# A change to a kernel

A Trainium2 kernel in raw Bass. Each change is traced through the code before it is run; then its result is given, and at the end why.

## The inputs

From the reference program:

~~~python
kernel_name = 'mk_seq_preln_d1_jaxref_r4_a006e2'
~~~

The reference program's inputs, by name, type and shape:

~~~text
L0_attn_x: float32 [2, 2048, 256]
L0_attn_wq: float32 [256, 256]
L0_attn_bq: float32 [256]
L0_attn_wk: float32 [256, 256]
L0_attn_bk: float32 [256]
L0_attn_wv: float32 [256, 256]
L0_attn_bv: float32 [256]
L0_attn_wo: float32 [256, 256]
L0_attn_bo: float32 [256]
L0_attn_w3d: float32 [3, 256]
L0_attn_b3d: float32 [3]
L0_ffn_gate_w: float32 [8, 256]
L0_ffn_gate_bias: float32 [8]
L0_ffn_w1: float32 [8, 256, 256]
L0_ffn_w3: float32 [8, 256, 256]
L0_ffn_w2: float32 [8, 256, 256]
L0_ffn_sw1: float32 [512, 256]
L0_ffn_sw3: float32 [512, 256]
L0_ffn_sw2: float32 [256, 512]
~~~

## The kernel

This version passes the check below. Parts that the changes do not touch are left out, as marked.

~~~python
import concourse.bass as bass
from concourse import mybir
from contextlib import ExitStack
P = 128
NB, S, D = 2, 2048, 256
NT = NB * S // P
TB = S // P
GT = 4
GB = TB // GT
KC = D // P
NX, TOPK = 8, 2
XW = D + NX
PW = 4 + NX
MW = XW + PW
VW = 2 * XW + 2
TRI = sum(S - P * k for k in range(TB))
KR = 32
NR = P
ONE_Q, ONE_K = 27, 29
NQ = 4
N_H, N_LH, N_LL, N_FQ, N_POS = 2, 4, 7, 14, 15
N_ACT, N_DVE = 10, 2
N_P = TB - GT + 2
N_LO = 4
NE = 8
NG = NT // GT
NS = 512
MC = NS // P
NSLOT = NT * TOPK + NX - 1
N_CHOSEN = 19
RW = D + 6
MEAN, RSTD, FIRST, HOME, W1, DW = range(D, RW)
NYS = 4
H = 16
SCALE = 1.0 / (D // H) ** 0.5
EPS = 1e-5
# ... lines 37 to 41 left out
ALU = mybir.AluOpType
ACT = mybir.ActivationFunctionType
AX = mybir.AxisListType
def wide_tile(T, i):
    return flat(T[:, bass.ds(i, 1), 0:XW])
def flat(ap):
    return ap.rearrange("p a n -> p (a n)")
def tile_of(T, i):
    return flat(T[:, bass.ds(i, 1), 0:D])
def attention_and_experts(nc, x, wv, bv, woT, bo, w3dT, b3d, gateT, gate_bias, wT, sw13T, sw2T, out):
    x_v = x.rearrange("b (t p) d -> p (b t) d", p=P)
    out_v = out.rearrange("b (t p) d -> p (b t) d", p=P)
    xs = nc.dram_tensor("slots_in", (NSLOT * P, RW), f32, kind="Internal").ap()
    ys = nc.dram_tensor("token_out", ((TOPK * NT + NSLOT) * P, D), f32, kind="Internal").ap()
# ... lines 56 to 58 left out
    X = outer.enter_context(nc.sbuf_tensor("X", [P, NT, XW], f32))
    st1 = outer.enter_context(nc.sbuf_tensor("st1", [P, NT, 6], f32))
    mv1 = outer.enter_context(nc.sbuf_tensor("mv1", [P, NT, 2], f32))
    ident = outer.enter_context(nc.sbuf_tensor("ident", [P, P], f32))
    eps_col = outer.enter_context(nc.sbuf_tensor("eps_col", [P, 1], f32))
    std1 = outer.enter_context(nc.sbuf_tensor("std1", [P, NT], f32))
    rstd1 = outer.enter_context(nc.sbuf_tensor("rstd1", [P, NT], f32))
    table = outer.enter_context(nc.sbuf_tensor("table", [P, 1], f32))
    before = outer.enter_context(nc.sbuf_tensor("before", [P, P], bf16))
    ones_b = outer.enter_context(nc.sbuf_tensor("ones_b", [P, P], bf16))
    one8 = outer.enter_context(nc.sbuf_tensor("one8", [P, NX], f32))
    keep = outer.enter_context(nc.sbuf_tensor("keep", [P, NX, NT], f32))
    rank = outer.enter_context(nc.sbuf_tensor("rank", [P, NX], f32))
    tile_id = outer.enter_context(nc.sbuf_tensor("tile_id", [P, NSLOT], f32))
    with ExitStack() as first:
        XT_hi = first.enter_context(nc.sbuf_tensor("XT_hi", [P, 2, KC, GT * P], f32r))
        XT_lo = first.enter_context(nc.sbuf_tensor("XT_lo", [P, 2, KC, GT * P], f32r))
    with ExitStack() as first:
        QT = first.enter_context(nc.sbuf_tensor("QT", [P, S], f32r))
        KTh = first.enter_context(nc.sbuf_tensor("KTh", [P, S], f32r))
        KTl = first.enter_context(nc.sbuf_tensor("KTl", [P, S], f32r))
    def whole_and_low(name, shape):
        with nc.sbuf_tensor(name + "_raw", shape, f32) as raw:
            pass
        return raw, outer.enter_context(nc.sbuf_tensor(name + "_lo", shape, f32r))
    sw13_hi = outer.enter_context(nc.sbuf_tensor("sw13_hi", [P, KC, 2 * NS], f32r))
    sw13_raw, sw13_lo = whole_and_low("sw13", [P, KC, 2 * NS])
    sw2_hi = outer.enter_context(nc.sbuf_tensor("sw2_hi", [P, MC, D], f32r))
    sw2_raw, sw2_lo = whole_and_low("sw2", [P, MC, D])
    with ExitStack() as first:
        XN = first.enter_context(nc.sbuf_tensor("XN2", [P, 2, GT, D], f32))
        XT2_hi = first.enter_context(nc.sbuf_tensor("XT2_hi", [P, 2, KC, GT * P], f32r))
        XT2_lo = first.enter_context(nc.sbuf_tensor("XT2_lo", [P, 2, KC, GT * P], f32r))
    with ExitStack() as ctx:
        def sb(name, shape, dt=f32):
            return ctx.enter_context(nc.sbuf_tensor(name, shape, dt))
        def sem(name):
            return ctx.enter_context(nc.semaphore(name))
        E = sb("E", [P, TRI])
        w3_raw = sb("w3_raw", [P, KC, PW])
        mean_of = sb("mean_of", [P, P])
# ... lines 100 to 106 left out
        shift = sb("shift", [P, XW])
        w3_sq = sb("w3_sq", [P, KC, 3])
        reach = sb("reach", [P, 3])
# ... lines 110 to 118 left out
        VO = sb("VO", [P, TB, VW], f32r)
# ... lines 120 to 131 left out
        with ExitStack() as first:
            def early(name, shape):
                return first.enter_context(nc.sbuf_tensor(name, shape, f32))
            wv_raw = early("wv_raw", [P, KC, D])
            woT_raw = early("woT_raw", [P, KC, D])
            FQ = early("FQ", [P, TB, P // KR, KR])
            FK = early("FK", [P, TB, P // KR, KR])
            wo_raw = early("wo_raw", [P, KC, D])
            bv_all = early("bv_all", [P, 2, KC, P])
            WoG = early("WoG", [P, KC, NX])
        E_hi = sb("E_hi", [P, NE, 512], f32r)
        E_lo = sb("E_lo", [P, NE, 512], f32r)
        bank = [ctx.enter_context(nc.psum_tensor(f"a_bank{i}", [P, 512], f32)) for i in range(8)]
        T_ps, V_ps = (bank[4:6], bank[6:8]), bank[0:4]
        M_ps = bank[0:2]
        c_ps, g_ps = bank[2][:, 0:D], bank[2][:, D:XW]
        w3_ps, reach_ps = bank[3][:, 0:PW], bank[3][:, PW:PW + 3]
        wo_ps, wog_ps = bank[6], bank[7][:, 0:KC * NX]
        P_ps = bank[4][:, 0:GT * PW].rearrange("p (t c) -> p t c", t=GT)
        F_ps = bank[4:8]
        O_ps = (bank[4:8], bank[0:4])
        Q_ps = bank[0:4]
        N_ps = bank[4:6]
        s_x = [sem(f"s_x_group{g}") for g in range(GB)]
        s_zero = sem("s_zero")
        s_wv = sem("s_wv")
        s_wo = sem("s_wo")
# ... lines 159 to 185 left out
        s_cps = sem("s_cps")
        s_bv = sem("s_bv")
# ... lines 188 to 205 left out
        s_c = sem("s_c")
        s_w3q = sem("s_w3q")
        s_rps = sem("s_rps")
        s_reach = sem("s_reach")
# ... lines 210 to 226 left out
        s_x1 = sem("s_x1")
        block = ctx.enter_context(nc.Block())
        def off(kt):
            return sum(S - P * k for k in range(kt))
        def block_of(Q, kt):
            q0 = max(P * kt, GT * P * Q)
            w = GT * P * (Q + 1) - q0
            at = off(kt) + q0 - P * kt
            return E[:, at:at + w], q0, w
        blocks = [(Q, kt) for Q in range(GB) for kt in range(GT * Q + GT)]
        NBLK = len(blocks)
# ... lines 238 to 240 left out
        N_HI_POOL = blocks.index((halves[1][0], 0))
        AHEAD = 3
        N_STAT = NBLK - 6 - TB
        NROW = sum(GT * half[-1] + GT for half in halves)
        TURNS = [("Q", 0), ("K", 0), ("Q", 1), ("K", 1), ("Q", 2), ("Q", 3), ("K", 2), ("K", 3)]
        N_FIRST = 3
        BY_DVE = (0, 2)
        def copied_by_act(n):
            return sum(2 if TURNS[m][0] == "K" else 1 for m in range(n) if m not in BY_DVE)
        def copied_by_dve(n):
            return sum(m in BY_DVE for m in range(n))
        def columns(g):
            return slice(g * GT * P, (g + 1) * GT * P)
        def row_of(half, kt):
            q0, q1 = max(P * kt, GT * P * half[0]), GT * P * (half[-1] + 1)
            return E[:, off(kt) + q0 - P * kt:off(kt) + q1 - P * kt]
# ... lines 257 to 277 left out
        def _(pool):
            pool.memset(ident[:, :], 0.0).then_inc(s_const, 1)
            pool.memset(part[:, :], 0.0).then_inc(s_const, 1)
            pool.memset(eps_col[:, :], EPS).then_inc(s_const, 1)
            pool.memset(mean_of[:, :], 1.0 / D).then_inc(s_const, 1)
            pool.memset(w3_raw[:, :, 3:4], 0.0).then_inc(s_const, 1)
            pool.memset(one_zero[:, :, 0], 1.0).then_inc(s_const, 1)
            pool.memset(one_zero[:, :, 1], 0.0).then_inc(s_const, 1)
# ... lines 286 to 292 left out
            for b in range(NB):
# ... lines 294 to 299 left out
                if b == 0:
# ... lines 301 to 305 left out
                    for k in range(2):
                        pool.tensor_copy(bv_all[:, k, :, :], bv_col[:, k, :].unsqueeze(2).to_broadcast([P, KC, P]))\
                            .then_inc(s_bv, 1)
                def add_shift(tiles):
                    for t in tiles:
                        pool.tensor_tensor(tile_of(X, b * TB + t), tile_of(X, b * TB + t), shift[:, 0:D], ALU.add)\
                            .then_inc(s_xc, 1)
                def diagonal(kt):
                    blk = E[:, off(kt):off(kt) + P]
                    pool.wait_ge(s_e2, b * NBLK + sq_blocks.index((kt // GT, kt)) + 1 + NQ)
                    pool.affine_select(out=blk, in_=blk, compare_op=ALU.is_ge, fill=1.0e30, base=0,
                                       pattern=[[1, P]], channel_multiplier=-1).then_inc(s_diag, 1)
                    pool.wait_ge(s_diag, 2 * (b * TB + kt) + 1)
                    pool.affine_select(out=blk, in_=blk, compare_op=ALU.not_equal, fill=0.0, base=0,
                                       pattern=[[1, P]], channel_multiplier=-1).then_inc(s_diag, 1)
                def high_part(n):
                    blk, _, w = block_of(*blocks[n])
                    pool.wait_ge(s_exp, b * NBLK + n + 1)
                    pool.wait_ge(s_eb, b * NBLK + n + 1)
                    pool.tensor_copy(E_hi[:, n % NE, 0:w], blk).then_inc(s_eh, 1)
                half = GT * len(halves[0])
                if b == 0:
                    pool.wait_ge(s_c, 1)
                    pool.wait_ge(s_bo, 16)
                    pool.tensor_tensor(shift[:, 0:D], shift[:, 0:D], bo_all[:, :], ALU.add).then_inc(s_shift, 1)
                    pool.wait_ge(s_shift, 1)
                pool.wait_ge(s_st, TB * (b + 1))
                def group_shift(g):
                    pool.wait_ge(s_T, KC * ((b * GB + g) + 1))
                    add_shift(range(g * GT, g * GT + GT))
# ... lines 336 to 377 left out
        def _(act):
            act.dma_start(wv_raw[:, :, :], wv.rearrange("(c p) n -> p c n", c=KC)).then_inc(s_wv, 16)
            act.dma_start(woT_raw[:, :, :], woT.rearrange("(c p) n -> p c n", c=KC)).then_inc(s_wo, 16)
            act.dma_start(w3_raw[:, :, 0:3], w3dT.rearrange("(c p) n -> p c n", c=KC)).then_inc(s_w3, 16)
            act.dma_start(w3_raw[:, :, 4:PW], gateT.rearrange("(c p) n -> p c n", c=KC)).then_inc(s_w3, 16)
            for k, row in enumerate((bv, bo)):
                act.dma_start(bv_col[:, k, :], row.rearrange("(c p) -> p c", c=KC), allow_slow_non_contiguous=True)\
                   .then_inc(s_bcol, 16)
            act.dma_start(b3_all[:, :], b3d.rearrange("(a n) -> a n", a=1).to_broadcast([P, 3])).then_inc(s_b3, 16)
            act.dma_start(bo_all[:, :], bo.rearrange("(a n) -> a n", a=1).to_broadcast([P, D])).then_inc(s_bo, 16)
            act.wait_ge(s_const, 11)
            for b in range(NB):
                def deviation(g0, n):
                    tiles = slice(g0 * GT, (g0 + n) * GT)
                    act.wait_ge(s_mv, TB * b + (g0 + n) * GT)
                    act.activation(std[:, tiles], mv[:, tiles, 1], ACT.Sqrt, bias=eps_col[:, 0:1]).then_inc(s_std, n)
                def group_hi(g):
                    for c in range(KC):
                        act.wait_ge(s_T, KC * (b * GB + g) + c + 1)
                        act.activation(XT_hi[:, g % 2, c, :], T_ps[g % 2][c][:, :], ACT.Copy).then_inc(s_xth, 1)
                def value_hi(g, j):
                    t = g * GT + j
                    act.wait_ge(s_vps[j % 2], 2 * (b * GB + g) + j // 2 + 1)
                    if g < GB - 1:
                        act.activation(X[:, b * TB + t, D:XW], V_ps[j][:, XW + 4:MW], ACT.Copy)
                    act.activation(VO[:, t, 0:XW], V_ps[j][:, 0:XW], ACT.Copy, scale=rstd[:, t:t + 1])\
                       .then_inc(s_voh, 1)
                group_hi(0)
                if b == 0:
                    deviation(0, 1)
                    for c in range(KC):
                        act.wait_ge(s_Mps, c + 1)
                        act.activation(M_hi[:, c, 0:XW], M_ps[c][:, 0:XW], ACT.Copy).then_inc(s_chi, 1)
                    act.wait_ge(s_cps, 1)
                    act.activation(shift[:, :], bank[2][:, 0:XW], ACT.Copy).then_inc(s_c, 1)
                    act.wait_ge(s_rps, 1)
                    act.activation(reach[:, :], reach_ps, ACT.Sqrt, scale=float(D * D)).then_inc(s_reach, 1)
                else:
                    deviation(0, GB)
                for g in range(GB):
                    if g + 1 < GB:
                        group_hi(g + 1)
                        if b == 0:
                            deviation(g + 1, 1)
                    act.wait_ge(s_rstd, b * GB + g + 1)
                    if g < GB - 1:
                        for j in range(GT):
                            value_hi(g, j)
                def key_terms(at, n, src):
                    act.activation(FK[:, :, 1, at:at + 3 * n].rearrange("p t (a c) -> p t a c", a=n),
                                   terms[:, :, src:src + 3].unsqueeze(2).to_broadcast([P, TB, n, 3]),
                                   ACT.Copy, scale=-2.0).then_inc(s_fka, 1)
                act.wait_ge(s_fz, 4 * (b + 1))
                act.wait_ge(s_f, N_POS * b + N_H)
                act.activation(FK[:, :, 0, 0:3], terms[:, :, 0:3], ACT.Copy, scale=-2.0).then_inc(s_fka, 1)
                act.activation(FQ[:, :, 0, 0:3], terms[:, :, 0:3], ACT.Copy).then_inc(s_fka, 1)
                key_terms(3, 2, 0)
                value_hi(GB - 1, 0)
                act.wait_ge(s_pos, N_P * b + N_P - 1)
                act.activation(X[:, b * TB + TB - GT:b * TB + TB, D:XW], P_ps[:, :, 4:PW], ACT.Copy).then_inc(s_xg, 1)
                act.wait_ge(s_f, N_POS * b + N_LH)
                key_terms(9, 3, 3)
# ... lines 440 to 445 left out
                def turn_out(n):
                    kind, g = TURNS[n]
                    act.wait_ge(s_ft, len(TURNS) * b + n + 1)
                    if kind == "Q":
                        act.activation(QT[0:NR, columns(g)], F_ps[n % 4][0:NR, :], ACT.Copy).then_inc(s_fr, 1)
                    else:
                        act.activation(KTh[0:NR, columns(g)], F_ps[n % 4][0:NR, :], ACT.Copy,
                                       scale=part[0:NR, 0:1]).then_inc(s_fr, 1)
                        act.activation(KTl[0:NR, columns(g)], F_ps[n % 4][0:NR, :], ACT.Copy,
                                       scale=part[0:NR, 1:2]).then_inc(s_fr, 1)
                for n in range(N_FIRST):
                    if n not in BY_DVE:
                        turn_out(n)
                def high_part(n):
                    blk, _, w = block_of(*blocks[n])
                    act.wait_ge(s_exp, b * NBLK + n + 1)
                    act.wait_ge(s_eb, b * NBLK + n + 1)
                    act.activation(E_hi[:, n % NE, 0:w], blk, ACT.Copy).then_inc(s_eh_act, 1)
                rows = n = 0
                for half in halves:
                    for kt in range(GT * half[-1] + GT):
# ... lines 467 to 470 left out
                        act.wait_ge(s_diag, 2 * (b * TB + kt) + 2)
                        act.activation(row, row, ACT.Sqrt).then_inc(s_dist, 1)
                    rows += GT * half[-1] + GT
                    act.wait_ge(s_dist, b * NROW + rows)
                    for Q in half:
                        for kt in range(GT * Q + GT):
                            blk = block_of(Q, kt)[0]
                            act.activation(blk, blk, ACT.Exp, scale=-SCALE).then_inc(s_exp, 1)
                            if n - AHEAD >= N_HI_POOL:
                                high_part(n - AHEAD)
# ... lines 481 to 483 left out
            act.wait_ge(s_mv1, TB)
            act.activation(std1[:, 0:TB], mv1[:, 0:TB, 1], ACT.Sqrt, bias=eps_col[:, 0:1]).then_inc(s_std1, 1)
            for c in range(KC):
                act.wait_ge(s_t0, c + 1)
                act.activation(XT2_hi[:, 0, c, :], N_ps[c][:, :], ACT.Copy).then_inc(s_h0, 1)
        @block.vector
        def _(dve):
# ... lines 491 to 494 left out
            def statistics(b, t):
                if t < TB:
                    if t % GT == 0:
                        dve.wait_ge(s_x[t // GT], 16 * b + 16)
                    dve.bn_stats(st[:, t, :], tile_of(X, b * TB + t)).then_inc(s_st, 1)
                if t >= 1:
                    dve.wait_ge(s_st, b * TB + t)
                    dve.bn_aggr(mv[:, t - 1, :], st[:, t - 1, :]).then_inc(s_mv, 1)
            def first_statistics(g):
                for t in range(g * GT, g * GT + GT):
                    if t == g * GT:
                        dve.wait_ge(s_x[g], 16)
                    dve.bn_stats(st[:, t, :], tile_of(X, t)).then_inc(s_st, 1)
                for t in range(g * GT, g * GT + GT):
                    dve.wait_ge(s_st, t + 1)
                    dve.bn_aggr(mv[:, t, :], st[:, t, :]).then_inc(s_mv, 1)
            def over_std(b, g0, n):
                tiles = slice(g0 * GT, (g0 + n) * GT)
                dve.wait_ge(s_std, b * GB + g0 + n)
                dve.reciprocal(rstd[:, tiles], std[:, tiles]).then_inc(s_rstd, n)
            def aggregate(t):
                dve.wait_ge(s_st1, t + 1)
                dve.bn_aggr(mv1[:, t, :], st1[:, t, :]).then_inc(s_mv1, 1)
            def group_lo(b, g):
                for c in range(KC):
                    dve.wait_ge(s_xth, KC * (b * GB + g) + c + 1)
                    dve.tensor_tensor(XT_lo[:, g % 2, c, :], T_ps[g % 2][c][:, :],
                                      XT_hi[:, g % 2, c, :].bitcast(f32), ALU.subtract).then_inc(s_xtl, 1)
# ... lines 523 to 530 left out
            for c in range(KC):
                dve.wait_ge(s_wmv, c + 1)
                dve.tensor_scalar(wv_raw[:, c, :], wv_raw[:, c, :], wmv[:, c, 0:1], None, ALU.subtract)\
                   .then_inc(s_wc, 1)
            first_statistics(0)
            dve.wait_ge(s_wot, 1)
            dve.tensor_copy(flat(wo_raw), wo_ps[:, :]).then_inc(s_wor, 1)
            group_lo(0, 0)
            dve.wait_ge(s_w3m, 1)
            dve.tensor_tensor(w3_raw[:, :, :], w3_raw[:, :, :],
                              w3_ps.unsqueeze(1).to_broadcast([P, KC, PW]), ALU.subtract).then_inc(s_w3c, 1)
            dve.wait_ge(s_w3c, 1)
            dve.tensor_copy(M_hi[:, :, XW:MW], w3_raw[:, :, :]).then_inc(s_w3c, 1)
            dve.tensor_tensor(w3_sq[:, :, :], w3_raw[:, :, 0:3], w3_raw[:, :, 0:3], ALU.mult).then_inc(s_w3q, 1)
            dve.wait_ge(s_w3c, 2)
            dve.tensor_tensor(M_lo[:, :, XW:MW], w3_raw[:, :, :], M_hi[:, :, XW:MW].bitcast(f32), ALU.subtract)\
               .then_inc(s_M, 1)
            dve.wait_ge(s_wog, 1)
            dve.tensor_copy(flat(WoG), wog_ps).then_inc(s_wogr, 1)
            first_statistics(1)
            for c in range(KC):
                dve.wait_ge(s_chi, c + 1)
                dve.tensor_tensor(M_lo[:, c, 0:XW], M_ps[c][:, 0:XW], M_hi[:, c, 0:XW].bitcast(f32), ALU.subtract)\
                   .then_inc(s_M, 1)
            over_std(0, 0, 1)
            def scale_of_positions():
                dve.wait_ge(s_reach, 1)
                dve.wait_ge(s_b3, 16)
                dve.tensor_reduce(most[:, 0:1], reach[:, :], AX.X, ALU.max).then_inc(s_magic, 1)
                dve.tensor_reduce(most[:, 1:2], b3_all[:, :], AX.X, ALU.max, apply_absolute_value=True)\
                   .then_inc(s_magic, 1)
# ... lines 562 to 569 left out
            for b in range(NB):
                def value_lo(g, j):
                    t = g * GT + j
                    dve.wait_ge(s_voh, b * TB + t + 1)
                    dve.scalar_tensor_tensor(out=VO[:, t, XW + 2:VW], in0=V_ps[j][:, 0:XW], scalar=rstd[:, t:t + 1],
                                             in1=VO[:, t, 0:XW].bitcast(f32), op0=ALU.mult,
                                             op1=ALU.subtract).then_inc(s_vol, 1)
                for g in range(GB):
                    if b == 0 and 1 < g + 1 < GB:
                        first_statistics(g + 1)
                    if g + 1 < GB:
                        group_lo(b, g + 1)
                        if b == 0:
                            over_std(0, g + 1, 1)
                    if b == 0 and g == 0:
                        dve.wait_ge(s_b3, 16)
                    dve.wait_ge(s_rstd, b * GB + g + 1)
# ... lines 587 to 597 left out
                def put(ins):
                    step[0] += 1
                    ins.then_inc(s_f, 1)
                def after(n):
                    dve.wait_ge(s_f, N_POS * b + n)
# ... lines 603 to 653 left out
                def split_lo(n):
                    blk, _, w = block_of(*blocks[n])
                    if n < N_HI_POOL:
                        dve.wait_ge(s_eh, b * N_HI_POOL + n + 1)
                    else:
                        dve.wait_ge(s_eh_act, (b + 1) * (NBLK - N_HI_POOL) + n + 1 - NBLK)
                    dve.tensor_tensor(E_lo[:, n % NE, 0:w], blk, E_hi[:, n % NE, 0:w].bitcast(f32),
                                      ALU.subtract).then_inc(s_el, 1)
# ... lines 662 to 667 left out
                def finish(Q, j):
# ... lines 669 to 679 left out
                    dve.scalar_tensor_tensor(out=wide_tile(X, t), in0=O_ps[Q % 2][j][:, 0:XW], scalar=rden[:, j:j + 1],
                                             in1=wide_tile(X, t), op0=ALU.mult, op1=ALU.add).then_inc(s_x1, 1)
                    dve.wait_ge(s_x1, t + 1 + 2 * GT)
                    dve.bn_stats(st1[:, t, :], tile_of(X, t)).then_inc(s_st1, 1)
                dve.wait_ge(s_lgc, b + 1)
# ... lines 685 to 714 left out
        def _(pe):
            pe.sem_inc(s_eb, NE)
            pe.wait_ge(s_const, 11)
            def group_transpose(b, g):
                G = b * GB + g
                pe.wait_ge(s_x[g], 16 * b + 16)
                for c in range(KC):
                    pe.wait_ge(s_xtl, KC * G + c + 1)
                    for j in range(GT):
                        mm = pe.transpose(T_ps[g % 2][c][:, j * P:(j + 1) * P],
                                          X[:, G * GT + j, c * P:(c + 1) * P], ident[:, :])
                    mm.then_inc(s_T, 1)
            def positions(b):
                g = GB - 1
                G = b * GB + g
                pe.wait_ge(s_xtl, KC * G + 3 * KC)
                for j in range(GT):
                    tok = slice(j * P, (j + 1) * P)
                    for c in range(KC):
                        hi, lo = XT_hi[:, g % 2, c, tok], XT_lo[:, g % 2, c, tok]
                        pe.matmul(P_ps[:, j, :], hi, M_hi[:, c, XW:MW], start=(c == 0), stop=False)
                        pe.matmul(P_ps[:, j, :], hi, M_lo[:, c, XW:MW], start=False, stop=False)
                        mm = pe.matmul(P_ps[:, j, :], lo, M_hi[:, c, XW:MW], start=False, stop=(c == KC - 1))
                mm.then_inc(s_pps, 1)
            def values(b, g, tiles):
                G = b * GB + g
                pe.wait_ge(s_xtl, KC * G + 3 * KC)
                for j in tiles:
                    pe.wait_ge(s_vol, GT * G + j + 1)
                    if G == 0 and j == 2:
                        pe.wait_ge(s_c, 1)
                    if G == 0 and j == 3:
                        pe.wait_ge(s_reach, 1)
                    tok = slice(j * P, (j + 1) * P)
                    w = MW if g < GB - 1 else XW
                    out = V_ps[j][:, 0:w]
                    for c in range(KC):
                        hi, lo = XT_hi[:, g % 2, c, tok], XT_lo[:, g % 2, c, tok]
                        pe.matmul(out, hi, M_hi[:, c, 0:w], start=(c == 0), stop=False)
                        pe.matmul(out, hi, M_lo[:, c, 0:w], start=False, stop=False)
                        mm = pe.matmul(out, lo, M_hi[:, c, 0:w], start=False, stop=(c == KC - 1))
                    mm.then_inc(s_vps[j % 2], 1)
            group_transpose(0, 0)
            pe.wait_ge(s_wo, 16)
            for cn in range(KC):
                for cd in range(KC):
                    mm = pe.transpose(wo_ps[:, cn * D + cd * P:cn * D + (cd + 1) * P],
                                      woT_raw[:, cd, cn * P:(cn + 1) * P], ident[:, :])
            mm.then_inc(s_wot, 1)
            pe.wait_ge(s_wc, KC)
            def value_weights(ci):
                for cd in range(KC):
                    pe.matmul(M_ps[ci][:, 0:D], wv_raw[:, cd, ci * P:(ci + 1) * P], woT_raw[:, cd, :],
                              start=(cd == 0), stop=(cd == KC - 1))
            value_weights(0)
            pe.wait_ge(s_w3, 32)
            for c in range(KC):
                mm = pe.matmul(w3_ps, mean_of[:, :], w3_raw[:, c, :], start=(c == 0), stop=(c == KC - 1))
            mm.then_inc(s_w3m, 1)
            value_weights(1)
            pe.wait_ge(s_wor, 1)
            pe.wait_ge(s_w3c, 1)
            for cd in range(KC):
                for cn in range(KC):
                    mm = pe.matmul(wog_ps[:, cd * NX:(cd + 1) * NX], wo_raw[:, cn, cd * P:(cd + 1) * P],
                                   w3_raw[:, cn, 4:PW], start=(cn == 0), stop=(cn == KC - 1))
            mm.then_inc(s_wog, 1)
            pe.wait_ge(s_bv, 2)
            for cd in range(KC):
                pe.matmul(c_ps, bv_all[:, 0, cd, :], woT_raw[:, cd, :], start=(cd == 0), stop=(cd == KC - 1))
            pe.wait_ge(s_wogr, 1)
            for ci in range(KC):
                for cd in range(KC):
                    mm = pe.matmul(M_ps[ci][:, D:XW], wv_raw[:, cd, ci * P:(ci + 1) * P], WoG[:, cd, :],
                                   start=(cd == 0), stop=(cd == KC - 1))
                mm.then_inc(s_Mps, 1)
            for cd in range(KC):
                pe.matmul(g_ps, bv_all[:, 0, cd, :], WoG[:, cd, :], start=(cd == 0), stop=False)
            for cn in range(KC):
                mm = pe.matmul(g_ps, bv_all[:, 1, cn, :], w3_raw[:, cn, 4:PW], start=False, stop=(cn == KC - 1))
            mm.then_inc(s_cps, 1)
            for b in range(NB):
                for g in range(GB):
                    if b == 0:
                        if g + 1 < GB:
                            group_transpose(0, g + 1)
                        if g == 0:
                            pe.wait_ge(s_w3q, 1)
                            for c in range(KC):
                                mm = pe.matmul(reach_ps, mean_of[:, :], w3_sq[:, c, :],
                                               start=(c == 0), stop=(c == KC - 1))
                            mm.then_inc(s_rps, 1)
                            pe.wait_ge(s_M, 4)
                        if g == GB - 1:
                            positions(0)
                        values(0, g, range(GT))
                    elif g == 0:
                        group_transpose(b, 1)
                        pe.wait_ge(s_x1, b * TB + 2 * GT)
                        values(b, 0, range(GT))
                    else:
                        if g + 1 < GB:
                            group_transpose(b, g + 1)
                        else:
                            positions(b)
                        values(b, g, range(GT))
                def copied(n):
                    pe.wait_ge(s_fr, N_ACT * b + copied_by_act(n))
                    pe.wait_ge(s_frd, N_DVE * b + copied_by_dve(n))
                def turn(n):
                    kind, g = TURNS[n]
                    pe.wait_ge(s_f, N_POS * b + (N_FQ if kind == "Q" else N_POS))
                    pe.wait_ge(s_fka, 5 * b + 5)
                    if n >= 4:
                        copied(n - 3)
                    F = FQ if kind == "Q" else FK
                    for j in range(GT):
                        mm = pe.transpose(F_ps[n % 4][0:NR, j * P:(j + 1) * P],
                                          F[:, g * GT + j, :, :].rearrange("p a n -> p (a n)"), ident[:, :])
                    mm.then_inc(s_ft, 1)
# ... lines 835 to 838 left out
                for n, (Q, kt) in enumerate(sq_blocks):
# ... lines 840 to 845 left out
                    key = slice(kt * P, (kt + 1) * P)
                    pe.matmul(Q_ps[n % NQ][:, 0:w], KTh[0:NR, key], QT[0:NR, q0:q0 + w], start=True, stop=False)
                    pe.matmul(Q_ps[n % NQ][:, 0:w], KTl[0:NR, key], QT[0:NR, q0:q0 + w], start=False, stop=True)\
                      .then_inc(s_q, 1)
                    if Q == first - 1 and N_FIRST + kt < len(TURNS):
                        turn(N_FIRST + kt)
                for n, (Q, kt) in enumerate(blocks):
                    if b + 1 < NB and n == NBLK - 1:
                        pe.wait_ge(s_x1, b * TB + 2 * GT + GT * (GB - 1))
                        group_transpose(b + 1, 0)
                    if b + 1 == NB and n == NBLK - 3:
                        pe.wait_ge(s_x1, b * TB + 2 * GT + GT * (GB - 1))
                        pe.wait_ge(s_xn0, GT)
                        for c in range(KC):
# ... lines 860 to 867 left out
                    for qt in range(q0, GT * Q + GT):
                        j = qt - GT * Q
                        if kt == 0:
                            pe.wait_ge(s_x1, b * TB + GT * Q + j + 1)
                        cols = slice((qt - q0) * P, (qt - q0 + 1) * P)
                        pe.matmul(O_ps[Q % 2][j][:, 0:XW + 2], E_hi[:, n % NE, cols], VO[:, kt, 0:XW + 2],
# ... lines 874 to 881 left out
    with ExitStack() as ctx:
        def sb(name, shape, dt=f32):
            return ctx.enter_context(nc.sbuf_tensor(name, shape, dt))
        def sem(name):
            return ctx.enter_context(nc.semaphore(name))
        mv, std, rstd = mv1, std1, rstd1
        XT_hi, XT_lo = XT2_hi, XT2_lo
        with ExitStack() as first:
            first.enter_context(nc.sbuf_tensor("rows_turned", [P, 3, 2 * KC * GT * P], f32))
            sg = first.enter_context(nc.sbuf_tensor("sg", [P, 2, GT * P], f32))
            h_hi = first.enter_context(nc.sbuf_tensor("h_hi", [P, 2, GT * P], f32r))
            with nc.sbuf_tensor("hf", [P, 2, GT * P], f32) as hf:
                pass
            h_lo = first.enter_context(nc.sbuf_tensor("h_lo", [P, 2, GT * P], f32r))
        XS = sb("XS", [P, 4, RW])
        XSN = sb("XSN", [P, 2, D])
# ... lines 898 to 904 left out
        YS = sb("YS", [P, NYS, D])
# ... lines 906 to 932 left out
        with nc.sbuf_tensor("W_hi", [P, KC, NX, 3 * D], f32r) as W_hi:
            with nc.sbuf_tensor("W_raw", [P, KC, NX, 3 * D], f32) as W_raw:
                pass
            with nc.sbuf_tensor("W_lo", [P, KC, NX, 3 * D], f32r) as W_lo:
                pass
        YG = sb("YG", [P, NT, TOPK, D])
        sb("W_rest", [P, 2 * KC * NX * 3 * D - NT * TOPK * D])
        bank = [ctx.enter_context(nc.psum_tensor(f"bank{i}", [P, 512], f32)) for i in range(8)]
# ... lines 941 to 990 left out
        N_XTL = KC
        N_EARLY = 3
        HALF = 6
        def place(G):
            return G % 2 if G < HALF else (G - HALF) % 2
        def group_to_add(n):
            return {2: [0], 3: [1], 4: [2], 5: [3, 4], 6: [5], 7: [6]}.get(n - MC * HALF, [])
        def pairs_to_add(n):
            return {1: [0], 2: [1], 3: [2], 4: [3, 4], 5: [5], 6: [6], 7: [7]}.get(n - MC * HALF, [])
        def rows_back(v):
            return 16 * len(range(v, NSLOT, NYS))
# ... lines 1002 to 1034 left out
            def scatter(t, k):
                pool.indirect_dma_start(out=xs,
                                        out_offset=bass.IndirectOffsetOnAxis(ap=slot[k][:, t:t + 1], axis=0),
                                        in_=X[:, t, 0:RW], in_offset=None).then_inc(s_sc[t // GT], 16)
# ... lines 1039 to 1050 left out
            def meta_of(i):
                row = XS[:, i % 4, :]
                pool.wait_ge(s_xs[i % 4], 16 * (i // 4) + 16)
                pool.wait_ge(s_sel, 2 * i + 2)
                pool.tensor_tensor(home[:, i:i + 1], back[:, i:i + 1], row[:, HOME:HOME + 1], ALU.add).then_inc(s_meta, 1)
                pool.tensor_tensor(by_weight[:, i:i + 1], is_first[:, i:i + 1], row[:, DW:DW + 1], ALU.mult)\
                    .then_inc(s_meta, 1)
                pool.wait_ge(s_meta, 2 * i + 2)
                pool.tensor_copy(to_row[:, i:i + 1], home[:, i:i + 1]).then_inc(s_mt, 1)
                pool.tensor_tensor(by_weight[:, i:i + 1], by_weight[:, i:i + 1], row[:, W1:W1 + 1], ALU.add)\
                    .then_inc(s_mt, 1)
# ... lines 1062 to 1072 left out
        def _(act):
            act.sem_inc(s_ys, 2)
            act.sem_inc(s_xth, KC)
            act.activation(std[:, TB:NT], mv[:, TB:NT, 1], ACT.Sqrt, bias=eps_col[:, 0:1]).then_inc(s_std, 1)
            act.activation(table[:, :], eps_col[:, :], ACT.Exp)
            def group_hi(G):
                for c in range(KC):
                    act.wait_ge(s_T, KC * G + c + 1)
                    act.activation(XT_hi[:, place(G), c, :], T_ps[c][:, :], ACT.Copy).then_inc(s_xth, 1)
            def gate_silu(n):
                act.wait_ge(s_g, n + 1)
                if n >= 2:
                    act.wait_ge(s_hf, n - 1)
                act.activation(sg[:, n % 2, :], G_ps[n % 2][:, :], ACT.Silu).then_inc(s_sg, 1)
            def chunk_hi(n):
                act.wait_ge(s_hf, n + 1)
                if n >= 2:
                    act.wait_ge(s_hu, n - 1)
                act.activation(h_hi[:, n % 2, :], hf[:, n % 2, :], ACT.Copy).then_inc(s_hh, 1)
            def shared(groups):
                for G in groups:
                    for n in range(MC * G, MC * G + MC):
# ... lines 1095 to 1101 left out
                        if 0 <= w < KC * NX:
                            act.activation(W_hi[:, w % KC, w // KC, :], W_raw[:, w % KC, w // KC, :],
                                           ACT.Copy).then_inc(s_wrh, 1)
            act.wait_ge(s_r, 3)
            act.activation(tmp[:, :, :], logit[:, :, :], ACT.Exp).then_inc(s_ex, 1)
            shared(range(HALF))
            def hidden_hi(i, v):
                act.wait_ge(s_hT, i + 1)
                act.activation(hT_hi[:, v, :, :], HT_ps[v][:, 0:D].rearrange("p (c n) -> p c n", c=KC), ACT.Copy)\
                   .then_inc(s_hTh, 1)
            def silu(i, v):
                act.wait_ge(s_s1, i + 1)
                act.activation(sr[:, v, :], S_ps[v][:, 0:D], ACT.Silu).then_inc(s_sr, 1)
            def tokens_hi(i, v):
                act.wait_ge(s_xsT, i + 1)
                act.activation(XST_hi[:, v, :, :], XT_ps[v][:, 0:D].rearrange("p (c n) -> p c n", c=KC), ACT.Copy)\
                   .then_inc(s_xsh, 1)
            def output(i, v):
                act.wait_ge(s_s2, i + 1)
                act.wait_ge(s_mt, 2 * i + 2)
                if i >= NYS:
                    act.wait_ge(s_yst[i % NYS], 16 * (i // NYS))
                act.activation(YS[:, i % NYS, :], Y_ps[v][:, 0:D], ACT.Copy, scale=by_weight[:, i:i + 1])\
                   .then_inc(s_ys, 1)
# ... lines 1126 to 1139 left out
        def _(dve):
# ... lines 1141 to 1145 left out
            def normalised(out, t):
                return dve.tensor_scalar(out, tile_of(X, t), flat(mv[:, bass.ds(t, 1), 0:1]), rstd[:, bass.ds(t, 1)],
                                         ALU.subtract, ALU.mult)
            def group_xn(G):
                for j in range(GT):
                    normalised(XN[:, place(G), j, :], G * GT + j).then_inc(s_xn, 1)
            def group_lo(G):
                for c in range(KC):
                    dve.wait_ge(s_xth, KC * G + c + 1)
                    dve.tensor_tensor(XT_lo[:, place(G), c, :], T_ps[c][:, :], XT_hi[:, place(G), c, :].bitcast(f32),
                                      ALU.subtract).then_inc(s_xtl, 1)
            def hidden_whole(n):
                dve.wait_ge(s_sg, n + 1)
                dve.wait_ge(s_u, n + 1)
                if n >= 2:
                    dve.wait_ge(s_hu, n - 1)
                dve.tensor_tensor(hf[:, n % 2, :], U_ps[n % 2][:, :], sg[:, n % 2, :], ALU.mult).then_inc(s_hf, 1)
            def hidden_low(n):
                dve.wait_ge(s_hh, n + 1)
                dve.tensor_tensor(h_lo[:, n % 2, :], hf[:, n % 2, :], h_hi[:, n % 2, :].bitcast(f32),
                                  ALU.subtract).then_inc(s_hl, 1)
            step = [0]
            def done(ins):
                step[0] += 1
                ins.then_inc(s_r, 1)
                dve.wait_ge(s_r, step[0])
            def over_e(ap):
                return ap[:, :].unsqueeze(2).to_broadcast([P, NT, NX])
            def over_t(ap):
                return ap[:, :].unsqueeze(1).to_broadcast([P, NT, NX])
# ... lines 1176 to 1189 left out
            for k in range(TOPK):
# ... lines 1191 to 1199 left out
                if k + 1 < TOPK:
                    hidden_low(0)
                    dve.tensor_scalar(X[:, :, FIRST], red2[:, :], -1.0, float(NX), ALU.mult, ALU.add).then_inc(s_cols, 1)
                    dve.wait_ge(s_cols, 3)
                    done(dve.scalar_tensor_tensor(out=biased[:, :, :], in0=pick[k][:, :, :], scalar=-3.0e38,
# ... lines 1205 to 1236 left out
            def slot_experts():
                done(dve.tensor_tensor(passed[:, :, :], tile_id[:, :].unsqueeze(2).to_broadcast([P, NSLOT, NX]),
                                       ends[:, :].unsqueeze(1).to_broadcast([P, NSLOT, NX]), ALU.is_ge))
                done(dve.tensor_reduce(which[:, :], passed[:, :, :], AX.X, ALU.add))
                done(dve.tensor_scalar(expert[:, :], which[:, :], float(NX - 1), None, ALU.min))
                dve.sem_inc(s_slot, 1)
            def add_routed(g):
                dve.wait_ge(s_zf, 2 * g + 2)
                for h in range(0, GT, 2):
                    tiles = slice(g * GT + h, g * GT + h + 2)
                    dve.wait_ge(s_yy, g * 2 + h // 2 + 1)
                    dve.tensor_tensor(X[:, tiles, 0:D], X[:, tiles, 0:D], YG[:, tiles, 0, :], ALU.add)\
                       .then_inc(s_y, 2)
            def add_pairs(g):
                dve.wait_ge(s_yg[g], 16 * TOPK)
                for h in range(0, GT, 2):
                    tiles = slice(g * GT + h, g * GT + h + 2)
                    dve.tensor_tensor(YG[:, tiles, 0, :], YG[:, tiles, 0, :], YG[:, tiles, 1, :], ALU.add)\
                       .then_inc(s_yy, 1)
            def add_shared(G, z):
                if z == 0:
                    dve.wait_ge(s_z, G + 1)
                else:
                    dve.wait_ge(s_hu, MC * G + MC)
                dve.wait_ge(s_sc[G], 16 * TOPK * GT)
                xz = X[:, G * GT + 2 * z:G * GT + 2 * z + 2, 0:D]
                dve.tensor_tensor(xz, xz, Z_ps[z][:, :].rearrange("p (t n) -> p t n", t=2), ALU.add).then_inc(s_zf, 1)
# ... lines 1264 to 1293 left out
            def hidden_lo(i, v):
                dve.wait_ge(s_hTh, i + 1)
                dve.tensor_tensor(hT_lo[:, v, :, :], HT_ps[v][:, 0:D].rearrange("p (c n) -> p c n", c=KC),
                                  hT_hi[:, v, :, :].bitcast(f32), ALU.subtract).then_inc(s_hTl, 1)
            def hidden(i, v):
                dve.wait_ge(s_sr, i + 1)
                dve.tensor_tensor(hr[:, v, :], S_ps[v][:, D:2 * D], sr[:, v, :], ALU.mult).then_inc(s_hr, 1)
            def slot_rows(i):
                dve.wait_ge(s_xs[i % 4], 16 * (i // 4) + 16)
                if i >= 2:
                    dve.wait_ge(s_xsT, i - 1)
                row = XS[:, i % 4, :]
                dve.tensor_scalar(XSN[:, i % 2, :], row[:, 0:D], row[:, MEAN:MEAN + 1], row[:, RSTD:RSTD + 1],
                                  ALU.subtract, ALU.mult).then_inc(s_sn, 1)
                dve.tensor_scalar(is_first[:, i:i + 1], row[:, FIRST:FIRST + 1], which[:, i:i + 1], None,
                                  ALU.is_equal).then_inc(s_sel, 1)
                dve.tensor_scalar(back[:, i:i + 1], row[:, FIRST:FIRST + 1], which[:, i:i + 1], -float(P * NT),
                                  ALU.is_equal, ALU.mult).then_inc(s_sel, 1)
            def tokens_lo(i, v):
                dve.wait_ge(s_xsh, i + 1)
                dve.tensor_tensor(XST_lo[:, v, :, :], XT_ps[v][:, 0:D].rearrange("p (c n) -> p c n", c=KC),
                                  XST_hi[:, v, :, :].bitcast(f32), ALU.subtract).then_inc(s_xsl, 1)
# ... lines 1316 to 1334 left out
        def _(pe):
            def three(out, a_hi, a_lo, b_hi, b_lo, start, stop, **kw):
                pe.matmul(out, a_hi, b_hi, start=start, stop=False, **kw)
                pe.matmul(out, a_hi, b_lo, start=False, stop=False, **kw)
                return pe.matmul(out, a_lo, b_hi, start=False, stop=stop, **kw)
            def group_transpose(G):
                pe.wait_ge(s_xn, GT * G + GT)
                for c in range(KC):
                    pe.wait_ge(s_xtl, N_XTL + KC * (G - 1) + c + 1)
                    for j in range(GT):
                        mm = pe.transpose(T_ps[c][:, j * P:(j + 1) * P], XN[:, place(G), j, c * P:(c + 1) * P],
                                          ident[:, :])
                    mm.then_inc(s_T, 1)
            def products(n):
                G, m = n // MC, n % MC
                pe.wait_ge(s_xtl, N_XTL + KC * G + KC)
                if n >= 2:
                    pe.wait_ge(s_hf, n - 1)
                for w, bk, s_ready in ((0, G_ps, s_g), (NS, U_ps, s_u)):
                    rows = slice(w + m * P, w + (m + 1) * P)
                    for c in range(KC):
                        mm = three(bk[n % 2][:, :], sw13_hi[:, c, rows], sw13_lo[:, c, rows],
                                   XT_hi[:, place(G), c, :], XT_lo[:, place(G), c, :], c == 0, c == KC - 1)
                    mm.then_inc(s_ready, 1)
# ... lines 1359 to 1385 left out
            def counts():
                pe.wait_ge(s_r, N_CHOSEN)
                rhs = chosen[:, :, :].rearrange("p t e -> p (t e)")
                pe.matmul(C_ps[0], before[:, :], rhs, start=True, stop=True)
                pe.matmul(C_ps[1], ones_b[:, :], rhs, start=True, stop=True).then_inc(s_cnt, 1)
# ... lines 1391 to 1398 left out
            def load_expert(i, q):
                pe.reg_load(expert_reg[q], expert[0:1, bass.ds(i, 1)])
            def weights(e, lo, hi):
                return [[w[:, c, bass.ds(e, 1), lo:hi].rearrange("p a n -> p (a n)") for w in (W_hi, W_lo)]
                        for c in range(KC)]
            def transpose_tokens(i, v, slot4, k4):
                pe.wait_ge(s_sn, i + 1)
                pe.wait_ge(s_xsl, i + 1)
                for c in range(KC):
                    mm = pe.transpose(XT_ps[v][:, c * P:(c + 1) * P], XSN[:, i % 2, c * P:(c + 1) * P], ident[:, :])
                mm.then_inc(s_xsT, 1)
            def gate_up(i, v, q):
                w = weights(pe.snap(expert_reg[q], min_val=0, max_val=NX - 1), 0, 2 * D)
                pe.wait_ge(s_xsl, i + 3)
                pe.wait_ge(s_hr, i + 1)
                for c in range(KC):
                    mm = three(S_ps[v][:, :], XST_hi[:, v, c, :], XST_lo[:, v, c, :], w[c][0], w[c][1],
                               c == 0, c == KC - 1)
                mm.then_inc(s_s1, 1)
            def transpose_hidden(i, v):
                pe.wait_ge(s_hr, i + 3)
                pe.wait_ge(s_hTl, i + 1)
                for c in range(KC):
                    mm = pe.transpose(HT_ps[v][:, c * P:(c + 1) * P], hr[:, v, c * P:(c + 1) * P], ident[:, :])
                mm.then_inc(s_hT, 1)
            def down(i, v, q):
                w = weights(pe.snap(expert_reg[q], min_val=0, max_val=NX - 1), 2 * D, 3 * D)
                pe.wait_ge(s_hTl, i + 3)
                pe.wait_ge(s_ys, i + 1)
                for c in range(KC):
                    mm = three(Y_ps[v][:, 0:D], hT_hi[:, v, c, :], hT_lo[:, v, c, :], w[c][0], w[c][1],
                               c == 0, c == KC - 1)
                mm.then_inc(s_s2, 1)
# ... lines 1432 to 1446 left out
def kernel(**inputs):
# ... lines 1448 to 1462 left out
    for name, v in laid.items():
        arrays[f"in_{name}_dram"] = v = _np.ascontiguousarray(v)
        args.append(nc.dram_tensor(f"in_{name}_dram", v.shape, _mybir.dt.from_np(v.dtype), kind="ExternalInput").ap())
    args.append(nc.dram_tensor("out_0_dram", (NB, S, D), f32, kind="ExternalOutput").ap())
# ... lines 1467 to 1470 left out
~~~

## The check

Each version is built for the chip and then run in the instruction-level simulator with its race detector on. The run must end, and the outputs must be finite and agree with the reference within bounds. A version can fail by a data race, a semaphore race, a deadlock, NaN or inf, wrong values, a read of memory that it has not written, or a refusal by the build. The simulator fills memory that was never written with NaN and refuses most reads of bytes that still belong to an earlier tile.

## Change 1, to the kernel above

~~~diff
--- before.py
+++ after.py
@@ -144,9 +144,8 @@
         bank = [ctx.enter_context(nc.psum_tensor(f"a_bank{i}", [P, 512], f32)) for i in range(8)]
         T_ps, V_ps = (bank[4:6], bank[6:8]), bank[0:4]
         M_ps = bank[0:2]
-        c_ps, g_ps = bank[2][:, 0:D], bank[2][:, D:XW]
-        w3_ps, reach_ps = bank[3][:, 0:PW], bank[3][:, PW:PW + 3]
-        wo_ps, wog_ps = bank[6], bank[7][:, 0:KC * NX]
+        c_ps, g_ps, reach_ps = bank[4][:, 0:D], bank[4][:, D:XW], bank[4][:, XW:XW + 3]
+        wo_ps, w3_ps, wog_ps = bank[2], bank[3][:, 0:PW], bank[3][:, 16:16 + KC * NX]
         P_ps = bank[4][:, 0:GT * PW].rearrange("p (t c) -> p t c", t=GT)
         F_ps = bank[4:8]
         O_ps = (bank[4:8], bank[0:4])
@@ -386,6 +385,7 @@
             act.dma_start(b3_all[:, :], b3d.rearrange("(a n) -> a n", a=1).to_broadcast([P, 3])).then_inc(s_b3, 16)
             act.dma_start(bo_all[:, :], bo.rearrange("(a n) -> a n", a=1).to_broadcast([P, D])).then_inc(s_bo, 16)
             act.wait_ge(s_const, 11)
+            act.activation(table[:, :], eps_col[:, :], ACT.Sqrt)
             for b in range(NB):
                 def deviation(g0, n):
                     tiles = slice(g0 * GT, (g0 + n) * GT)
@@ -405,24 +405,27 @@
                 group_hi(0)
                 if b == 0:
                     deviation(0, 1)
+                    group_hi(1)
                     for c in range(KC):
                         act.wait_ge(s_Mps, c + 1)
                         act.activation(M_hi[:, c, 0:XW], M_ps[c][:, 0:XW], ACT.Copy).then_inc(s_chi, 1)
-                    act.wait_ge(s_cps, 1)
-                    act.activation(shift[:, :], bank[2][:, 0:XW], ACT.Copy).then_inc(s_c, 1)
-                    act.wait_ge(s_rps, 1)
-                    act.activation(reach[:, :], reach_ps, ACT.Sqrt, scale=float(D * D)).then_inc(s_reach, 1)
                 else:
                     deviation(0, GB)
                 for g in range(GB):
                     if g + 1 < GB:
-                        group_hi(g + 1)
+                        if b > 0 or g > 0:
+                            group_hi(g + 1)
                         if b == 0:
                             deviation(g + 1, 1)
                     act.wait_ge(s_rstd, b * GB + g + 1)
                     if g < GB - 1:
                         for j in range(GT):
                             value_hi(g, j)
+                    if b == 0 and g == 0:
+                        act.wait_ge(s_cps, 1)
+                        act.wait_ge(s_rps, 1)
+                        act.activation(shift[:, :], bank[4][:, 0:XW], ACT.Copy).then_inc(s_c, 1)
+                        act.activation(reach[:, :], reach_ps, ACT.Sqrt, scale=float(D * D)).then_inc(s_reach, 1)
                 def key_terms(at, n, src):
                     act.activation(FK[:, :, 1, at:at + 3 * n].rearrange("p t (a c) -> p t a c", a=n),
                                    terms[:, :, src:src + 3].unsqueeze(2).to_broadcast([P, TB, n, 3]),
@@ -545,9 +548,9 @@
             dve.wait_ge(s_w3c, 2)
             dve.tensor_tensor(M_lo[:, :, XW:MW], w3_raw[:, :, :], M_hi[:, :, XW:MW].bitcast(f32), ALU.subtract)\
                .then_inc(s_M, 1)
+            first_statistics(1)
             dve.wait_ge(s_wog, 1)
             dve.tensor_copy(flat(WoG), wog_ps).then_inc(s_wogr, 1)
-            first_statistics(1)
             for c in range(KC):
                 dve.wait_ge(s_chi, c + 1)
                 dve.tensor_tensor(M_lo[:, c, 0:XW], M_ps[c][:, 0:XW], M_hi[:, c, 0:XW].bitcast(f32), ALU.subtract)\
@@ -741,10 +744,6 @@
                 pe.wait_ge(s_xtl, KC * G + 3 * KC)
                 for j in tiles:
                     pe.wait_ge(s_vol, GT * G + j + 1)
-                    if G == 0 and j == 2:
-                        pe.wait_ge(s_c, 1)
-                    if G == 0 and j == 3:
-                        pe.wait_ge(s_reach, 1)
                     tok = slice(j * P, (j + 1) * P)
                     w = MW if g < GB - 1 else XW
                     out = V_ps[j][:, 0:w]
@@ -771,6 +770,7 @@
             for c in range(KC):
                 mm = pe.matmul(w3_ps, mean_of[:, :], w3_raw[:, c, :], start=(c == 0), stop=(c == KC - 1))
             mm.then_inc(s_w3m, 1)
+            group_transpose(0, 1)
             value_weights(1)
             pe.wait_ge(s_wor, 1)
             pe.wait_ge(s_w3c, 1)
@@ -779,39 +779,45 @@
                     mm = pe.matmul(wog_ps[:, cd * NX:(cd + 1) * NX], wo_raw[:, cn, cd * P:(cd + 1) * P],
                                    w3_raw[:, cn, 4:PW], start=(cn == 0), stop=(cn == KC - 1))
             mm.then_inc(s_wog, 1)
-            pe.wait_ge(s_bv, 2)
-            for cd in range(KC):
-                pe.matmul(c_ps, bv_all[:, 0, cd, :], woT_raw[:, cd, :], start=(cd == 0), stop=(cd == KC - 1))
             pe.wait_ge(s_wogr, 1)
             for ci in range(KC):
                 for cd in range(KC):
                     mm = pe.matmul(M_ps[ci][:, D:XW], wv_raw[:, cd, ci * P:(ci + 1) * P], WoG[:, cd, :],
                                    start=(cd == 0), stop=(cd == KC - 1))
                 mm.then_inc(s_Mps, 1)
-            for cd in range(KC):
-                pe.matmul(g_ps, bv_all[:, 0, cd, :], WoG[:, cd, :], start=(cd == 0), stop=False)
-            for cn in range(KC):
-                mm = pe.matmul(g_ps, bv_all[:, 1, cn, :], w3_raw[:, cn, 4:PW], start=False, stop=(cn == KC - 1))
-            mm.then_inc(s_cps, 1)
+            def constants():
+                pe.wait_ge(s_bv, 2)
+                for cd in range(KC):
+                    pe.matmul(c_ps, bv_all[:, 0, cd, :], woT_raw[:, cd, :], start=(cd == 0), stop=(cd == KC - 1))
+                for cd in range(KC):
+                    pe.matmul(g_ps, bv_all[:, 0, cd, :], WoG[:, cd, :], start=(cd == 0), stop=False)
+                for cn in range(KC):
+                    mm = pe.matmul(g_ps, bv_all[:, 1, cn, :], w3_raw[:, cn, 4:PW], start=False, stop=(cn == KC - 1))
+                mm.then_inc(s_cps, 1)
+                pe.wait_ge(s_w3q, 1)
+                for c in range(KC):
+                    mm = pe.matmul(reach_ps, mean_of[:, :], w3_sq[:, c, :], start=(c == 0), stop=(c == KC - 1))
+                mm.then_inc(s_rps, 1)
             for b in range(NB):
                 for g in range(GB):
                     if b == 0:
-                        if g + 1 < GB:
+                        if g == 1:
+                            pe.wait_ge(s_c, 1)
+                            pe.wait_ge(s_reach, 1)
+                        if 1 < g + 1 < GB:
                             group_transpose(0, g + 1)
                         if g == 0:
-                            pe.wait_ge(s_w3q, 1)
-                            for c in range(KC):
-                                mm = pe.matmul(reach_ps, mean_of[:, :], w3_sq[:, c, :],
-                                               start=(c == 0), stop=(c == KC - 1))
-                            mm.then_inc(s_rps, 1)
                             pe.wait_ge(s_M, 4)
                         if g == GB - 1:
                             positions(0)
                         values(0, g, range(GT))
+                        if g == 0:
+                            constants()
                     elif g == 0:
                         group_transpose(b, 1)
-                        pe.wait_ge(s_x1, b * TB + 2 * GT)
-                        values(b, 0, range(GT))
+                        for j in range(GT):
+                            pe.wait_ge(s_x1, b * TB + GT + j + 1)
+                            values(b, 0, [j])
                     else:
                         if g + 1 < GB:
                             group_transpose(b, g + 1)
~~~

### Trace

1. Hunks in order.
 - Bank map: `c_ps, g_ps, reach_ps` go to bank 4, columns 0:256, 256:264, 264:267. `wo_ps` goes to bank 2, `w3_ps` to bank 3 columns 0:12, `wog_ps` to bank 3 columns 16:32.
 - ACT: a Sqrt of `eps_col` into `table` after `s_const`.
 - ACT: `group_hi(1)` moves before the `M_hi` copies. The `shift` and `reach` reads move behind the `value_hi(0, j)` calls.
 - DVE: `first_statistics(1)` moves before the `s_wog` wait.
 - PE `values`: the `s_c` and `s_reach` waits at j = 2, 3 go.
 - PE: `group_transpose(0, 1)` moves behind `w3_ps`.
 - PE: the c, g and reach products become `constants()`, called after `values(0, 0)`. The `s_c` and `s_reach` waits come at g = 1.
 - PE, b = 1, g = 0: one `s_x1` wait becomes four, each before one `values(b, 0, [j])`.

2. Early PE order with banks: transpose group 0 (4, 5), `wo_ps` (2), `value_weights(0)` (0), `w3_ps` (3), transpose group 1 (6, 7), `value_weights(1)` (1), `wog_ps` (3), gate columns of `M_ps` (0, 1), `values(0, 0)` (0 to 3), `constants()` (4). Can group 1's transpose meet an old user of banks 6 and 7? Both `wo_ps` and `wog_ps` have left them. Its wait is `s_xtl >= 3, 4`. The wait `KC * G + 3 * KC` for a complete group G implies an initial value of 4 (2 for each of two slots), so it is met at the start. `s_x[1] >= 16` guards X.

3. Bank 3 holds `w3_ps`, then `wog_ps`. DVE's subtract reads `w3_ps` and increments `s_w3c`; PE has `pe.wait_ge(s_w3c, 1)` before the `wog_ps` products. The second `s_w3c` instruction copies `w3_raw`, no PSUM. Columns 0:12 and 16:32 are disjoint, and the `start` of `wog_ps` clears the bits of a group that is complete and read. `values(0, 0, 3)` follows `pe.wait_ge(s_wogr, 1)`, after DVE's read of `wog_ps`. Closed by those two waits.

4. Bank 2 holds `wo_ps`, all 512 columns. DVE's `tensor_copy(flat(wo_raw), ...)` increments `s_wor`, and PE waits `s_wor >= 1` before `wog_ps`, far ahead of V_ps[2]. Between the transposes and that wait PE writes banks 0, 3, 6, 7, 1 only, so DVE's read of bank 2 meets no PE write.

5. Banks 0 and 1: `values(0, 0)` needs `M_ps` read by ACT and DVE. PE still has `pe.wait_ge(s_M, 4)`, DVE's `M_lo` waits `s_chi`, and `M_hi` waits `s_Mps`. The printed `s_M` increments are 1 + KC = 3; the fourth is in a line left out. A fourth increment behind `s_reach` would matter, since `s_reach` now needs `values(0, 0)`; nothing printed puts it there. It is an open point, not a finding.

6. Bank 4: is group 0's transposed data read before `c_ps` overwrites it? `values(0, 0)` waits `s_xtl >= 0 + 6`, that is 4 initial plus both `group_lo(0, 0)` increments, each of which waited `s_xth` from ACT. So both readers of banks 4 and 5 have finished. `constants()` follows on PE, whose matmuls start and complete in program order.

7. Accumulation in bank 4: c finishes, then g starts, then reach starts. The Trainium skill says a first matmul clears the bits, not the data, over the whole bank and written quadrants. No group is open when the next starts, so 0:256 and 256:264 keep their values. ACT waits both `s_cps` and `s_rps` before reading, so no PE write to bank 4 overlaps ACT's read. Next writer: `group_transpose(0, 2)` at g = 1, behind `s_c >= 1` and `s_reach >= 1`. `P_ps` and `F_ps` come later in PE order. Columns end at 267, below 512.

8. Operands of `constants()`: `bv_all` (Pool, `s_bv >= 2`), `woT_raw` (`s_wo`), `WoG` (`s_wogr`), `w3_raw` (`s_w3c`), `w3_sq` (`s_w3q`), `mean_of` (Pool, `s_const >= 11`). The early buffers share space with `E_hi` and `E_lo`, whose first writes need `s_exp` of b = 0. Those follow the distance products, later on PE than `constants()`. Is the old data intact? FQ and FK are separate members of the same stack, so their zeroing does not touch `woT_raw`. Intact.

9. Deadlock check for b = 0. ACT: `group_hi(0)`, `deviation(0, 1)`, then `group_hi(1)` waits `s_T >= 3, 4`. PE reaches group 1's transpose after `s_wo`, `s_wc`, `s_w3`, none of which needs ACT compute. DVE: `group_lo(0, 0)` needs `group_hi(0)`; `first_statistics(1)` needs only DMA; `s_wog` needs `s_wor` and `s_w3c`, both issued earlier on DVE. Then `s_chi` needs ACT past `group_hi(1)`, which holds. ACT's `deviation(1, 1)` needs `s_mv >= 8`, given before `s_wog`. `s_rstd >= 1` comes from `over_std(0, 0, 1)`.

10. ACT then runs `value_hi(0, 0..3)`, needing `s_vps`. PE's `s_vol` waits are 1 to 4. For G = 1 they are 5 to 8, matching `value_lo` of group 0 on top of an initial 4, so group 0 needs nothing from DVE's `value_lo`. PE goes on to `constants()`, ACT to `s_c` and `s_reach`, PE to group 2, ACT to `group_hi(2)`. Even if the partly omitted `scale_of_positions` is called on DVE at g = 0, its `s_reach` wait is met by PE and ACT without DVE beyond `group_lo(0, 0)`, `s_M` and rstd, subject to step 5. Pool's `s_c` wait comes after its `s_bv` copies, so it holds back nothing that `constants()` needs.

11. Slot reuse: `group_hi(1)` writes XT_hi slot 1, unused so far. `group_hi(2)` writes slot 0 after `s_T >= 5`, on PE behind `values(0, 0)`, as is `group_lo(0, 2)`. Pool's shift of X still waits `s_st >= 16` and `s_T` of the group, so transposes and statistics have read X.

12. New Sqrt: source `eps_col` is one of the Pool memsets covered by `s_const >= 11`; `table` is [P, 1] fp32, outer-allocated, and its only other printed use is ACT's write in the next block. Operands are legal SBUF ones.

13. b = 1: the offset in `finish`'s `dve.wait_ge(s_x1, t + 1 + 2 * GT)` gives an initial 8. Banks 0 to 3 last hold `O_ps[1]` of Q = 3, tiles 12 + j. `finish(3, j)` brings `s_x1` to 8 + 12 + j + 1 = 21 + j. New waits: 16 + 4 + j + 1 = 21 + j, for j = 0: 21, j = 3: 24, the old value. V_ps[j] and O_ps[1][j] are the same bank j, so each write follows that bank's read. The existing kt = 0 rule has the same form: Q = 2, j = 0 waits 9, which is `finish(0, 0)`.

14. Does starting early expose other readers? ACT's `value_hi` then writes VO tile j and X tile 16 + j. PE's b = 0 reads of VO precede in program order; `finish` uses other X tiles and other banks. `values` waits `s_xtl >= 14` inside; that and `s_x1 >= 24` were both required before any value product in the old order, so neither can depend on one.

15. Weighing: the riskiest new access is `constants()` writing bank 4 between groups 0 and 2. It is closed by `pe.wait_ge(s_xtl, KC * G + 3 * KC)` before and the `s_c` and `s_reach` waits at g = 1 after. What remains open is the unseen fourth `s_M` increment, whose place could make a cycle. No printed line fails, so the forecast is a pass.

Verdict before the run: it passes the check (chance of passing: 88 in 100).

### Result

The version passed the check. It also gave the right result on a Trainium2 chip.

## Why change 1 passed

A near version failed with a data race:

~~~text
PsumBankConflict: PSUM bank conflict (core 0): Activation READ(a_bank4) and the earlier PE WRITE(a_bank4) both use PSUM bank 4, partitions 0-31, and nothing orders them: the earlier instruction is PE instruction #66 and engine Activation is only synchronized with PE instructions through #64.
Prior Instruction I-2164 :  PE Matmult out=[dt.float32@a_bank4_set+264:[[512, 128], [1, 3]]] in=[dt.float32@w3_sq_set+3:[[6, 128], [1, 3]], dt.float32@mean_of_set:[[128, 128], [1, 128]]] start_tensor_calc=False stop_tensor_calc=True tile_size=(128, 128) tile_position=(0, 0)  update:S[s_rps]++1
[cut]
~~~

From that version to this one:

~~~diff
--- before.py
+++ after.py
@@ -424,6 +424,6 @@
                     if b == 0 and g == 0:
                         act.wait_ge(s_cps, 1)
+                        act.wait_ge(s_rps, 1)
                         act.activation(shift[:, :], bank[4][:, 0:XW], ACT.Copy).then_inc(s_c, 1)
-                        act.wait_ge(s_rps, 1)
                         act.activation(reach[:, :], reach_ps, ACT.Sqrt, scale=float(D * D)).then_inc(s_reach, 1)
                 def key_terms(at, n, src):
~~~

The change puts `c_ps`, `g_ps` and `reach_ps` together in bank 4. PE writes c and g, signals `s_cps`, then writes reach with two more matmuls and signals `s_rps`. The tightest spot is ACT's copy of `bank[4][:, 0:XW]` into `shift`: its columns 0:264 are complete at `s_cps`, but the reach matmuls may still be writing columns 264:267 of the same bank. Here `act.wait_ge(s_rps, 1)` stands before that copy, so PE has finished with the bank.

The near version had that wait after the copy. Its message names the pair: an Activation READ of `a_bank4`, and PE #66, the Matmult at offset 264 that updates `s_rps`, while ACT was synchronized only through #64. The gap of two is the KC = 2 reach matmuls. The deciding rule, in both the message and the Trainium skill's PSUM page, is that two engines must be kept apart by bank and quadrant, not by column. The kernel before the change had c and g in bank 2 and reach in bank 3, so waiting for `s_cps` alone was enough.

On the other side, PE's waits for `s_c` and `s_reach` at g = 1 hold `group_transpose(0, 2)` back from bank 4 until both ACT reads are done.

The trace in hindsight. The forecast was right. Step 7 decided it: ACT waits for both `s_cps` and `s_rps` before reading, so no PE write to bank 4 overlaps the read. That is exactly the order the near version lacked. Step 15 names the waits before and after `constants()` but leaves out the `s_rps` wait that step 7 had found. Step 5 left open where the fourth `s_M` increment stands, and step 10 leaned on it and on the partly omitted `scale_of_positions`; the finished run settles that no cycle arises there. The initial counts of `s_xtl` (4), `s_vol` (4) and `s_x1` (8) were inferred from the waits, as their lines are left out.

To carry over. When a change packs several matmul results into one PSUM bank, check that each other engine's first read of that bank waits for every PE write to any column of it in a quadrant that the read touches, not only for the columns it reads, except writes that themselves wait for that read, as those of `wog_ps` do in bank 3.
